# A change to a kernel

A Trainium2 kernel in raw Bass. Each change is traced through the code before it is run; then its result is given, and at the end why.

## The inputs

From the reference program:

~~~python
kernel_name = 'mk_prb_d1_jaxref_r4_d99979'
_drawn_inputs = setup_inputs
def setup_inputs(seed: int=0):
    np.random.seed(seed)
    _w = jnp.asarray
    def _L0_attn_setup():
        import math
        import jax, jax.numpy as jnp
        import numpy as np
        N_EMBD = 256
        N_HEAD = 16
        HEAD_DIM = N_EMBD // N_HEAD
        def alibi_slopes(n_heads):
            start = 2.0 ** (-2.0 ** (-(math.log2(n_heads) - 3)))
            return np.array([start * start ** i for i in range(n_heads)], dtype=np.float32)
        key = jax.random.key(seed)
        k1, k2, k3 = jax.random.split(key, 3)
        B, T, C = (2, 512, N_EMBD)
        x = jax.random.normal(k1, (B, T, C), dtype=jnp.float32)
        w_attn = jax.random.normal(k2, (3 * C, C), dtype=jnp.float32) * (1.0 / math.sqrt(C))
        w_proj = jax.random.normal(k3, (C, C), dtype=jnp.float32) * (1.0 / math.sqrt(C))
        return {'x': x, 'w_attn': w_attn, 'w_proj': w_proj}
    _L0_attn_in = _L0_attn_setup()
    def _L0_ffn_setup():
        import jax, jax.numpy as jnp
        import numpy as np
        K = 2
        CAP_FACTOR = 1.25
        key = jax.random.key(seed)
        ks = jax.random.split(key, 6)
        B, T, C, H, E = (8, 512, 256, 1024, 8)
        return {'x': jax.random.normal(ks[0], (B, T, C), dtype=jnp.float32), 'Wr': jax.random.normal(ks[1], (C, E), dtype=jnp.float32) * 0.02, 'W1': jax.random.normal(ks[2], (E, C, H), dtype=jnp.float32) * 0.02, 'b1': jax.random.normal(ks[3], (E, H), dtype=jnp.float32) * 0.02, 'W2': jax.random.normal(ks[4], (E, H, C), dtype=jnp.float32) * 0.02, 'b2': jax.random.normal(ks[5], (E, C), dtype=jnp.float32) * 0.02}
    _L0_ffn_in = _L0_ffn_setup()
    _d = {'L0_attn_x': _L0_attn_in['x'], 'L0_attn_w_attn': _L0_attn_in['w_attn'], 'L0_attn_w_proj': _L0_attn_in['w_proj'], 'L0_ffn_Wr': _L0_ffn_in['Wr'], 'L0_ffn_W1': _L0_ffn_in['W1'], 'L0_ffn_b1': _L0_ffn_in['b1'], 'L0_ffn_W2': _L0_ffn_in['W2'], 'L0_ffn_b2': _L0_ffn_in['b2']}
    _x0 = _d['L0_attn_x']
    _d['L0_attn_x'] = jax.random.normal(jax.random.fold_in(jax.random.key(seed), 1), (32, 512, 256), dtype=_x0.dtype)
    del _x0
    return _d
def setup_inputs(seed=0):
    import zlib
    import numpy as np
    out = dict(_drawn_inputs(seed))
    spreads = {}
    factors = {'L0_ffn_b1': 34.903, 'L0_ffn_b2': 8.0}
    for name, (base, spread) in spreads.items():
        noise = np.random.default_rng([zlib.crc32(name.encode()), seed]).standard_normal(out[name].shape)
        drawn = base * np.exp(spread * noise) if base else spread * noise
        out[name] = jnp.asarray(drawn.astype(out[name].dtype))
    for name, factor in factors.items():
        out[name] = (out[name] * factor).astype(out[name].dtype)
    return out
~~~

## The kernel

This version passes the check below. Parts that the changes do not touch are left out, as marked.

~~~python
from contextlib import ExitStack
import concourse.bass as bass
from concourse import mybir
F32 = mybir.dt.float32
F16 = mybir.dt.float16
BF16 = mybir.dt.bfloat16
U32 = mybir.dt.uint32
U16 = mybir.dt.uint16
I32 = mybir.dt.int32
ALU = mybir.AluOpType
ACT = mybir.ActivationFunctionType
AX = mybir.AxisListType
RMAX = bass.bass_isa.ReduceOp.max
P = 128
T, C = 512, 256
NT = T // P
NC = C // P
NH, HD = 16, 16
E, HF = 8, 1024
# ... lines 20 to 29 left out
HPG = 4
NG = NH // HPG
HALF = NH // 2
LEAD = 6
P_OFF = {0: 0, 1: 512, 3: 896, 2: 1024}
P_LEN = 1280
SCORE_UNITS = ((0,), (1, 3), (2,))
NU = len(SCORE_UNITS)
ROW_ALIBI, ROW_MAX = 64, 96
# ... lines 39 to 43 left out
def first_batch(b):
    return isinstance(b, int) and b == 0
def apart(eng):
    eng.nop(nofuse=True)
class Count:
    def __init__(self, before):
        self.before, self.n = before, 0
# ... lines 51 to 53 left out
def attention_phase(nc, top, x, waT, wpT, wr, c_mask, c_kbias, c_ident, c_ident32, c_maskT, xhl_dram, acc_dram,
                    qk_dram, logits, scales):
    NB = x.shape[0]
    x_v = x.rearrange("b (j p) c -> b p j c", p=P)
    with ExitStack() as ctx:
        def sb(name, shape, dt):
            return ctx.enter_context(nc.sbuf_tensor(name, shape, dt))
        def ps(name, shape, dt):
            return ctx.enter_context(nc.psum_tensor(name, shape, dt))
        def sem(name):
            return top.enter_context(nc.semaphore(name))
        def sc(n, lo=0, hi=P):
            return scales[lo:hi, n:n + 1]
        wa32 = sb("wa32", [P, NC, 3 * C], F32)
        wp32 = sb("wp32", [P, NC, C], F32)
        wr32 = sb("wr32", [P, NC, E], F32)
        wa = sb("wa", [P, 2, NC, 3 * C], F16)
        wp = sb("wp", [P, 2, NC, C], F16)
        wrs = sb("wrs", [P, NC, 2, E], F16)
        mask_q = sb("mask_q", [P, T], F32)
        ident = sb("ident", [P, P], F16)
        ident32 = sb("ident32", [P, P], F32)
        identb = sb("identb", [P, P], BF16)
        mask_k = sb("mask_k", [P, P], BF16)
        xin = sb("xin", [P, NT, C], F32)
        stats = sb("stats", [P, NT, 6], F32)
        mv = sb("mv", [P, NT, 2], F32)
        rstd = sb("rstd", [P, 4, NT], F32)
        xs = sb("xs", [P, NT, C], F32)
        xhl = sb("xhl", [P, NT, 2, C], F16)
        xT = sb("xT", [P, 2, NC, T], F16)
# ... lines 85 to 90 stand in the diff
        c_rows = sb("c_rows", [2 * HPG * NT, 2, P], F16)
        probs = sb("probs", [P, 2, HPG, P_LEN], F32)
        y_sums = sb("y_sums", [P, T], F32)
        y_rec = sb("y_rec", [P, NT, HPG], F32)
        y_nrm = sb("y_nrm", [P, NT, C], F32)
        y_hl = sb("y_hl", [P, 2, NT, C], F16)
        yT = sb("yT", [P, 2, NC, T], F16)
        x_res = sb("x_res", [P, NT, C], F32)
        acc = sb("acc", [P, NT, C], F32)
        ps_max = ps("ps_max", [P, 2, T], F32)
        ps_st = ps("ps_st", [P, 2, T], F32)
        ps_y = ps("ps_y", [P, T], F32)
        ps_c = ps("ps_c", [P, T], F32)
        ps_m = ps("ps_m", [P, 2, T], F32)
# ... lines 105 to 109 left out
        s_fill = sem("s_fill")
        s_kb = sem("s_kb")
        with nc.Block() as block:
            @block.sync
            def _(sp):
# ... lines 115 to 120 left out
                sp.wait_ge(s_fill, 3)
# ... lines 122 to 125 left out
            def _(dve):
# ... lines 127 to 149 left out
                dve.tensor_scalar(sc(A_INV), sc(A_POW), X_SCALE, None, ALU.mult).then_inc(s_sc, 1)
# ... lines 151 to 158 left out
                dve.tensor_scalar(sc(KS), sc(SQ), sc(A_INV), None, ALU.mult).then_inc(s_sc, 1)
                dve.wait_ge(s_sc, own.next())
                dve.tensor_scalar(sc(QS), sc(KS), HD ** -0.5, None, ALU.mult).then_inc(s_sc, 1)
# ... lines 162 to 169 left out
                dve.wait_ge(s_fill, 3)
                rows = slice(ROW_ALIBI, ROW_ALIBI + 3)
# ... lines 172 to 174 left out
            def _(pool):
                pool.memset(q_st[:], 0.0).then_inc(s_fill, 1)
                pool.memset(k_st[:], 0.0).then_inc(s_fill, 1)
                pool.wait_ge(s_fill, 2)
                pool.memset(k_st[ROW_MAX:ROW_MAX + 2], ROW_UP).then_inc(s_fill, 1)
                pool.wait_ge(s_fill, 3)
                pool.memset(v_ones[:], 1.0).then_inc(s_fill, 1)
# ... lines 182 to 184 left out
            def _(act):
                act.wait_ge(s_sc, 17)
                act.activation(wa[:, 0], wa32[:], ACT.Copy, scale=sc(A_POW)).then_inc(s_whi, 1)
                act.activation(wp[:, 0], wp32[:], ACT.Copy, scale=sc(P_POW)).then_inc(s_whi, 1)
                for c in range(NC):
                    act.activation(wrs[:, c, 0, :], wr32[:, c, :], ACT.Copy, scale=sc(R_POW)).then_inc(s_whi, 1)
# ... lines 191 to 193 left out
        guess_made = sem("guess_made")
        root_made = sem("root_made")
        xhl_split = sem("xhl_split")
        xhl_stored = sem("xhl_stored")
        t_ready = sem("t_ready")
        xt_hi = sem("xt_hi")
        xt_lo = sem("xt_lo")
        r_ready = sem("r_ready")
        r_kept = sem("r_kept")
        qk_ready = sem("qk_ready")
        qk_hi = sem("qk_hi")
# ... lines 205 to 210 stand in the diff
        m_done = sem("m_done")
        c_split = sem("c_split")
        c_turned = sem("c_turned")
        c_kept = sem("c_kept")
        c_in = [sem(f"c_in{g}") for g in range(NG)]
        st_ready = sem("st_ready")
        exp_done = sem("exp_done")
        pv_ready = sem("pv_ready")
        y_kept = sem("y_kept")
        y_turned = sem("y_turned")
        y_rec_made = sem("y_rec_made")
        y_normed = sem("y_normed")
        y_split = sem("y_split")
        yt_ready = sem("yt_ready")
        yt_hi = sem("yt_hi")
        yt_lo = sem("yt_lo")
        xr_landed = sem("xr_landed")
        p_ready = sem("p_ready")
        p_kept = sem("p_kept")
        acc_stored = sem("acc_stored")
        UNITS = NH * NT
        STU = NH * NU
# ... lines 233 to 243 left out
        with nc.Block() as block:
            @block.sync
            def _(sp):
# ... lines 247 to 250 left out
                def store_xhl(b):
                    sp.wait_ge(xhl_split, 2 * b + 2)
                    sp.dma_start(xhl_dram[b], xhl[:]).then_inc(xhl_stored, 16)
                def store_q(b, h):
                    sp.wait_ge(qk_lo, 4 * b + 2 * h + 1)
# ... lines 256 to 258 left out
                def store_k(b, h):
                    sp.wait_ge(qk_lo, 4 * b + 2 * h + 2)
# ... lines 261 to 263 left out
                def stack_qk(b, g):
                    if not first_batch(b):
                        sp.wait_ge(st_ready, STU * (b - 1) + (g + 1) * HPG * NU)
# ... lines 267 to 269 left out
                    for qk, stack in ((0, q_st), (1, k_st)):
                        rows = qk_dram[b, g // 2, qk].rearrange("n (d h) t -> (n d) h t", h=HALF)
                        sp.dma_start(stack[0:3 * HD, g * HPG:(g + 1) * HPG, :], rows[:, heads, :]
                                     ).then_inc(qk_stacked[g], 16)
                def rows_c(b, g):
                    sp.wait_ge(c_kept, 4 * b + g + 1)
                    for part in range(2):
                        n = HPG * NT
                        sp.dma_start(q_st[ROW_MAX + part:ROW_MAX + part + 1, g * HPG:(g + 1) * HPG, :]
                                     .rearrange("o h (t q) -> o (h t) q", q=P),
                                     c_rows[part * n:(part + 1) * n, g % 2, :]).then_inc(c_in[g], 16)
                def load_res(b):
                    if not first_batch(b):
                        sp.wait_ge(p_kept, 2 * b)
                    sp.dma_start(x_res[:], x_v[b]).then_inc(xr_landed, 16)
                def store_acc(b):
                    for n in range(2):
                        sp.wait_ge(p_kept, 2 * b + n + 1)
# ... lines 288 to 325 left out
                sp.wait_ge(xhl_stored, 16 * NB)
                sp.wait_ge(acc_stored, 32 * NB)
            @block.gpsimd
            def _(pool):
                def root(b):
# ... lines 331 to 333 left out
                    for step in range(4):
# ... lines 335 to 339 left out
                        apart(pool)
# ... lines 341 to 345 left out
                def split_x(b):
                    pool.wait_ge(xs_made, b + 1)
                    if not first_batch(b):
                        pool.wait_ge(t_ready, 2 * b)
                        pool.wait_ge(xhl_stored, 16 * b)
                    apart(pool)
                    pool.tensor_copy(xhl[:, :, 0, :], xs[:]).then_inc(xhl_split, 1)
                    pool.wait_ge(xhl_split, 2 * b + 1)
                    pool.tensor_tensor(xhl[:, :, 1, :], xs[:], xhl[:, :, 0, :], ALU.subtract).then_inc(xhl_split, 1)
                def split_y(b):
                    if not first_batch(b):
                        pool.wait_ge(yt_ready, 2 * b)
                    pool.wait_ge(y_normed, 4 * b + 4)
                    apart(pool)
# ... lines 360 to 366 stand in the diff
                        root(i + 2)
                        split_x(i + 2)
                for b in range(2):
                    root(b)
                    split_x(b)
                run_turns(pool, turn)
                split_y(NB - 1)
            @block.vector
            def _(dve):
                LN_STEPS = 2 * NT + 2
                def statistics(b):
                    dve.wait_ge(x_landed, 16 * (b + 1))
                    for j in range(NT):
                        dve.bn_stats(stats[:, j, :], xin[:, j, :]).then_inc(ln_own, 1)
                def guess(b):
                    own = Count(LN_STEPS * b + NT)
                    dve.wait_ge(ln_own, own.before)
                    apart(dve)
# ... lines 385 to 398 left out
                def scale_x(b):
                    dve.wait_ge(root_made, ROOT_STEPS * (b + 1))
                    if not first_batch(b):
                        dve.wait_ge(xhl_split, 2 * b)
# ... lines 403 to 406 left out
                def keep_xt(b):
                    dve.wait_ge(t_ready, 2 * b + 2)
                    dve.tensor_copy(xT[:, 1], ps_m[:, 1, :].bitcast(F16).rearrange("p (c t) -> p c t", c=NC)
                                    ).then_inc(xt_lo, 1)
                def keep_logits(b):
                    dve.wait_ge(r_ready, b + 1)
                    dve.tensor_reduce(logits[:, b], ps_m[:, 0, 0:NT * 2 * E].rearrange("p (j l e) -> p j e l", j=NT, l=2),
                                      AX.X, ALU.add).then_inc(r_kept, 1)
                def low_qk(b, n):
                    h, qk = n // 2, n % 2
                    dve.wait_ge(qk_hi, 4 * b + n + 1)
                    dve.scalar_tensor_tensor(qk_rows[:, h, qk, 1, :], ps_m[:, 1 - qk, :], sc(KS if qk else QS),
                                             qk_rows[:, h, qk, 0, :], ALU.mult, ALU.subtract).then_inc(qk_lo, 1)
                def maximum(b, h, qt):
                    g, j = h // HPG, h % HPG
                    dve.wait_ge(m_ready, UNITS * b + h * NT + qt + 1)
# ... lines 423 to 428 left out
                def negate(b, g):
                    dve.wait_ge(m_done, UNITS * b + (g + 1) * HPG * NT)
# ... lines 431 to 437 left out
                def normalise(b, g):
                    if g == 0 and not first_batch(b):
                        dve.wait_ge(y_split, 2 * b)
                    dve.wait_ge(y_turned, 4 * b + g + 1)
                    rows = ps_y[:].rearrange("p (t j s d) -> p t j s d", t=NT, j=HPG, s=2)
                    dve.reciprocal(y_rec[:], rows[:, :, :, 1, 0]).then_inc(y_rec_made, 1)
                    dve.wait_ge(y_rec_made, 4 * b + g + 1)
                    dve.scalar_tensor_tensor(
                        y_nrm[:, :, g * HPG * HD:(g + 1) * HPG * HD].rearrange("p t (j d) -> p t j d", j=HPG),
                        rows[:, :, :, 0, :], sc(Y_SC),
                        y_rec[:].rearrange("p t (j o) -> p t j o", o=1).to_broadcast([P, NT, HPG, HD]),
                        ALU.mult, ALU.mult).then_inc(y_normed, 1)
                def keep_yt(b):
                    dve.wait_ge(yt_ready, 2 * b + 2)
                    dve.tensor_copy(yT[:, 1], ps_m[:, 1, :].bitcast(F16).rearrange("p (c t) -> p c t", c=NC)
                                    ).then_inc(yt_lo, 1)
                def add_input(b, n):
                    if n == 0:
                        dve.wait_ge(xr_landed, 16 * (b + 1))
                        if not first_batch(b):
                            dve.wait_ge(acc_stored, 32 * b)
                    dve.wait_ge(p_ready, 2 * b + n + 1)
                    dve.scalar_tensor_tensor(acc[:, 2 * n:2 * n + 2], ps_m[:, 1 - n, :].rearrange("p (j c) -> p j c", c=C),
# ... lines 461 to 488 stand in the diff
                        head = ahead(i, h, front)
                        for qt in range(NT):
                            if qt == 2:
                                between(i, h, first, norm, front)
                            if head:
                                maximum(*head, qt)
                        if head and head[1] % HPG == HPG - 1:
                            negate(head[0], head[1] // HPG)
                statistics(0)
                guess(0)
                scale_x(0)
                statistics(1)
                guess(1)
                keep_xt(0)
                scale_x(1)
                keep_logits(0)
                for n in range(4):
                    low_qk(0, n)
# ... lines 507 to 514 left out
                add_input(NB - 1, 0)
                add_input(NB - 1, 1)
            @block.scalar
            def _(act):
                def keep_xt(b):
                    act.wait_ge(t_ready, 2 * b + 1)
                    act.activation(xT[:, 0], ps_m[:, 0, :].bitcast(F16).rearrange("p (c t) -> p c t", c=NC), ACT.Copy
                                   ).then_inc(xt_hi, 1)
                def keep_yt(b):
                    act.wait_ge(yt_ready, 2 * b + 1)
                    act.activation(yT[:, 0], ps_m[:, 0, :].bitcast(F16).rearrange("p (c t) -> p c t", c=NC), ACT.Copy
                                   ).then_inc(yt_hi, 1)
                def high_qk(b, n):
                    h, qk = n // 2, n % 2
                    act.wait_ge(qk_ready, 4 * b + n + 1)
                    if not first_batch(b):
                        act.wait_ge(qk_stored[h], 64 * b)
                    act.activation(qk_rows[:, h, qk, 0, :], ps_m[:, 1 - qk, :], ACT.Copy, scale=sc(KS if qk else QS)
                                   ).then_inc(qk_hi, 1)
# ... lines 534 to 543 stand in the diff
                        act.wait_ge(c_in[g - 2], 32 * (b + 1))
                    elif not first_batch(b):
                        act.wait_ge(c_in[g + 2], 32 * b)
                    act.activation(c_rows[:, g % 2, :], ps_c[0:2 * HPG * NT, 0:P // 2].bitcast(F16), ACT.Copy
                                   ).then_inc(c_kept, 1)
                def exps(b, h):
                    g, j = h // HPG, h % HPG
                    if j == 0 and (g >= 2 or not first_batch(b)):
                        act.wait_ge(pv_ready, 4 * b + g - 1)
                    for u in range(NU):
                        n = h * NU + u
                        act.wait_ge(st_ready, STU * b + n + 1)
                        size = min(T, P_LEN - u * T)
                        act.activation(probs[:, g % 2, j, u * T:u * T + size], ps_st[:, n % 2, 0:size], ACT.Exp,
                                       scale=sc(S_INV)).then_inc(exp_done, 1)
                def keep_y(b, g):
                    act.wait_ge(pv_ready, 4 * b + g + 1)
                    if g or not first_batch(b):
                        act.wait_ge(y_turned, 4 * b + g)
                    act.activation(y_sums[:], ps_y[:], ACT.Copy).then_inc(y_kept, 1)
                def turn(i, first=False, norm=True, front=True):
                    for h in range(NH):
                        head = ahead(i, h - 1, front)
# ... lines 567 to 654 stand in the diff
                        pe.wait_ge(qk_stacked[h // HPG], 32 * (b + 1))
                    if u >= 2 or not first_batch(b):
                        pe.wait_ge(m_done, UNITS * b + u - 1)
                    n = (qt + 1) * P
                    pe.matmul(ps_max[:, qt % 2, 0:n], q_st[0:K_MAXIMA, h, qt * P:n], k_st[0:K_MAXIMA, h, 0:n],
                              start=True, stop=True).then_inc(m_ready, 1)
                def turn_c(b, g):
                    pe.wait_ge(c_split, 2 * (4 * b + g) + 2)
                    if g >= 1 or not first_batch(b):
                        pe.wait_ge(c_kept, 4 * b + g)
                    pe.transpose(ps_c[0:2 * HPG * NT, 0:P // 2].bitcast(F16),
                                 c_hl[:, g % 2].rearrange("p l n -> p (l n)"), ident[:]).then_inc(c_turned, 1)
                def scores(b, h, u):
                    n = h * NU + u
                    if n % (HPG * NU) == 0:
                        pe.wait_ge(c_in[h // HPG], 32 * (b + 1))
                    if n >= 2 or not first_batch(b):
                        pe.wait_ge(exp_done, STU * b + n - 1)
                    for kt in SCORE_UNITS[u]:
                        at, size = P_OFF[kt] - u * T, T - kt * P
                        pe.matmul(ps_st[:, n % 2, at:at + size], k_st[0:K_SCORES, h, kt * P:(kt + 1) * P],
                                  q_st[0:K_SCORES, h, kt * P:T], start=True, stop=False, skip_group_check=True)
# ... lines 677 to 699 stand in the diff
                        for qt in range(NT):
                            if head:
                                score_maxima(*head, qt)
                            if qt == 0 and head_before and head_before[1] % HPG == HPG - 1:
# ... lines 704 to 751 stand in the diff
    N = NB * NT
    with ExitStack() as ctx:
        def sb(name, shape, dt):
            return ctx.enter_context(nc.sbuf_tensor(name, shape, dt))
        def sem(name):
            return top.enter_context(nc.semaphore(name))
        def sc(n):
            return scales[:, n:n + 1]
        stage = w2s[:].rearrange("p l k e n -> p (l k e n)").bitcast(F32).rearrange("p (e n) -> p e n", e=E)
        RING = 4
        ring = sb("ring", [P, RING, NC * HF], F32)
# ... lines 763 to 766 left out
        brow = sb("brow", [P, NB], F32)
# ... lines 768 to 773 left out
        before = sb("before", [P, NB, NT, E], BF16)
# ... lines 775 to 789 left out
        with nc.Block() as block:
# ... lines 791 to 819 left out
            def _(act):
                act.wait_ge(s_route, 1)
                act.activation(t1[:], t0[:], ACT.Exp, scale=sc(R_INV)).then_inc(s_exp, 1)
                act.wait_ge(s_pow, 1)
                for e in range(E):
                    act.activation(w1s[:, 0, :, e, :], stage[:, e].rearrange("p (c h) -> p c h", c=NC), ACT.Copy,
                                   scale=sc(W1_POW)).then_inc(s_hi, 1)
                act.wait_ge(s_c, 6 * 16)
                act.activation(b1s[:], b1s[:], ACT.Copy, scale=sc(H_POW)).then_inc(s_b1, 1)
                act.wait_ge(s_pow, 2)
                for e in range(E):
# ... lines 831 to 833 left out
                    act.activation(w2s[:, 0, :, e, :], ring[:, e % RING].rearrange("p (k n) -> p k n", k=NM), ACT.Copy,
                                   scale=sc(W2_POW)).then_inc(s_hi, 1)
# ... lines 836 to 847 left out
            def _(dve):
# ... lines 849 to 910 left out
                dve.scalar_tensor_tensor(sc(BOUND), sc(V_1), float(C), sc(V_B), ALU.mult, ALU.add).then_inc(s_own, 1)
# ... lines 912 to 975 left out
def expert_phase(nc, top, c_iota, xhl_dram, acc_dram, y_dram, out, scales, spare, pos_slot, weight,
                 row_of, w1s, w2s, b1s, b2b):
    NB = pos_slot.shape[1]
# ... lines 979 to 983 left out
    MH = NM // 2
    with ExitStack() as ctx:
        def sb(name, shape, dt):
            return ctx.enter_context(nc.sbuf_tensor(name, shape, dt))
        def ps(name, shape, dt):
            return ctx.enter_context(nc.psum_tensor(name, shape, dt))
        def sem(name):
            return top.enter_context(nc.semaphore(name))
        def sc(n):
            return scales[:, n:n + 1]
# ... lines 994 to 1025 left out
        with nc.Block() as block:
            @block.sync
            def _(sp):
# ... lines 1029 to 1076 left out
                sp.wait_ge(out_stored, 16 * NB)
                sp.wait_ge(o_stored, NTI * E * 16 * NQ)
            @block.gpsimd
            def _(pool):
                def high_h(q, e):
                    for n in range(NM // 2):
# ... lines 1083 to 1090 left out
                        at = n % 2 * 2
                        pool.tensor_copy(hs[:, n // 2, 0, at:at + 2], relu[:, at:at + 2]).then_inc(h_hi, 1)
# ... lines 1093 to 1118 left out
            def _(act):
# ... lines 1120 to 1127 left out
                def hidden(q, e):
                    for m in range(NM):
# ... lines 1130 to 1133 left out
                        act.activation(relu[:, m % 4], ps_h[:, (NM * e + m) % H_BANKS, 0:GS], ACT.Relu,
                                       bias=b1s[:, e, m:m + 1], scale=sc(UP_SC)).then_inc(relued, 1)
# ... lines 1136 to 1147 left out
            def _(dve):
# ... lines 1149 to 1165 left out
                def low_h(q, e, half):
                    for n in range(2 * half, 2 * half + 2):
                        dve.wait_ge(h_hi, NM // 2 * (E * q + e) + n + 1)
                        at = n % 2 * 2
                        dve.tensor_tensor(hs[:, half, 1, at:at + 2], relu[:, at:at + 2], hs[:, half, 0, at:at + 2],
                                          ALU.subtract).then_inc(h_lo, 1)
                def keep_y(q, e):
                    for t, (lo, hi) in enumerate(TILES):
                        u = NTI * (E * q + e) + t
                        dve.wait_ge(o_ready, u + 1)
                        if e or not first_batch(q):
                            dve.wait_ge(o_stored, NTI * 16 * (E * q + e))
                        dve.scalar_tensor_tensor(yo[0:hi - lo, t], ps_o[0:hi - lo, t, 0:C],
                                                 scales[0:hi - lo, DOWN_SC:DOWN_SC + 1], b2b[0:hi - lo, e],
                                                 ALU.mult, ALU.add).then_inc(o_kept, 1)
# ... lines 1181 to 1227 left out
            def _(pe):
                def dispatch(q, bb):
# ... lines 1230 to 1232 left out
                    for c in range(NC):
                        for part in range(2):
                            for half in range(2):
                                if c or part or bb or not first_batch(q):
                                    if part:
                                        pe.wait_ge(xb_hi, 4 * n + 2 * c + half + 1)
                                    else:
                                        pe.wait_ge(xb_lo, 4 * n + 2 * c + half - 1)
# ... lines 1241 to 1246 left out
                def up(q, e, half):
# ... lines 1248 to 1250 left out
                    for m in range(half * MH, (half + 1) * MH):
# ... lines 1252 to 1254 left out
                        terms = [(l, r, c) for c in range(NC) for l, r in ((0, 0), (1, 0), (0, 1))]
# ... lines 1256 to 1260 left out
                def down(q, e, half):
                    pe.wait_ge(h_lo, NM // 2 * (E * q + e) + 2 * (half + 1))
                    for t, (lo, hi) in enumerate(TILES):
# ... lines 1264 to 1266 left out
                        terms = [(l, r, k) for k in range(MH) for l, r in ((0, 0), (0, 1), (1, 0))]
# ... lines 1268 to 1287 left out
def program(nc, x, waT, wpT, wr, w1, b1T, w2, b2, c_mask, c_kbias, c_ident, c_ident32, c_maskT, c_tri, c_erank, c_erow, c_brow,
            c_iota, out):
    NB = x.shape[0]
    xhl_dram = nc.dram_tensor("xhl_scratch", [NB, P, NT, 2, C], F16, kind="Internal").ap()
    acc_dram = nc.dram_tensor("acc_scratch", [NB, P, NT, C], F32, kind="Internal").ap()
    qk_dram = nc.dram_tensor("qk_scratch", [NB, 2, 2, 3, P, T], F16, kind="Internal").ap()
# ... lines 1294 to 1313 left out
def constants(nb):
# ... lines 1315 to 1320 left out
    for _ in range(3):
        part = rest.astype(np.float16)
# ... lines 1323 to 1341 left out
def qkv_columns(w):
    import numpy as np
    qk = w[:2 * C].reshape(2, 2, HALF, HD, C).transpose(0, 1, 3, 2, 4).reshape(2 * C, C)
# ... lines 1345 to 1368 left out
~~~

## The check

Each version is built for the chip and then run in the instruction-level simulator with its race detector on. The run must end, and the outputs must be finite and agree with the reference within bounds. A version can fail by a data race, a semaphore race, a deadlock, NaN or inf, wrong values, a read of memory that it has not written, or a refusal by the build. The simulator fills memory that was never written with NaN and refuses most reads of bytes that still belong to an earlier tile. The race detector takes semaphore waits and drains, with what follows from them, as order. Queue order serves between TensorE's matmuls and transposes, except in the row-tile case below; on another engine it does not order a compute instruction's write after an earlier compute instruction's read, whatever the distance. It also counts as data races, when nothing orders them, two engines on one PSUM bank and 32-partition quadrant, reads included; two matmuls from different row tiles of one tiling mode into one bank and quadrant; and two Pool instructions in which different Q7 cores both read or both write the same 16 partitions, the cores being counted from each operand's start partition. A wait on an engine's compute instruction covers its earlier compute instructions. Most reads of SBUF or PSUM bytes last written under another tensor's name are refused, padding included.

## Change 1, to the kernel above

~~~diff
--- before.py
+++ after.py
@@ -85,6 +85,7 @@
         qk_rows = sb("qk_rows", [P, 2, 2, 2, T], F16)
         q_st = sb("q_st", [P, NH, T], F16)
         k_st = sb("k_st", [P, NH, T], F16)
+        v_next = sb("v_next", [P, NT, C], F32)
         v_ones = sb("v_ones", [P, NT, NH, 2 * HD], F32)
         maxima = sb("maxima", [P, 2, HPG * NT], F32)
         c_hl = sb("c_hl", [P, 2, 2, HPG * NT], F16)
@@ -205,6 +206,7 @@
         qk_lo = sem("qk_lo")
         v_ready = sem("v_ready")
         v_kept = sem("v_kept")
+        v_placed = sem("v_placed")
         qk_stored = [sem(f"qk_stored{h}") for h in range(2)]
         qk_stacked = [sem(f"qk_stacked{g}") for g in range(NG)]
         m_ready = sem("m_ready")
@@ -360,7 +362,15 @@
                     pool.tensor_copy(y_hl[:, 0], y_nrm[:]).then_inc(y_split, 1)
                     pool.wait_ge(y_split, 2 * b + 1)
                     pool.tensor_tensor(y_hl[:, 1], y_nrm[:], y_hl[:, 0], ALU.subtract).then_inc(y_split, 1)
+                def place_v(b):
+                    pool.wait_ge(v_kept, 2 * b + 2)
+                    if not first_batch(b):
+                        pool.wait_ge(pv_ready, 4 * b)
+                    apart(pool)
+                    pool.tensor_copy(v_ones[:, :, :, 0:HD], v_next[:].rearrange("p j (h d) -> p j h d", d=HD)
+                                     ).then_inc(v_placed, 1)
                 def turn(i, first=False, norm=True, front=True):
+                    place_v(i)
                     if not first:
                         split_y(i - 1)
                     if norm:
@@ -461,28 +471,28 @@
                                              sc(ACC_SC), x_res[:, 2 * n:2 * n + 2], ALU.mult, ALU.add
                                              ).then_inc(p_kept, 1)
                 def between(i, h, first, norm, front):
+                    if front:
+                        if h == 1:
+                            keep_xt(i + 1)
+                        if h == 3:
+                            keep_logits(i + 1)
+                        if h in (4, 5, 7, 8):
+                            low_qk(i + 1, (4, 5, 7, 8).index(h))
                     if not first:
-                        if h == 2:
+                        if h == 3:
                             normalise(i - 1, 3)
-                        if h == 8:
+                        if h == 10:
                             keep_yt(i - 1)
-                        if h in (10, 11):
-                            add_input(i - 1, h - 10)
-                    if front:
-                        if h == 3:
-                            keep_xt(i + 1)
-                        if h == 4:
-                            keep_logits(i + 1)
-                        if h in (4, 5, 6, 7):
-                            low_qk(i + 1, h - 4)
-                    if h in (6, 10, 14):
-                        normalise(i, (h - 6) // 4)
+                        if h in (12, 13):
+                            add_input(i - 1, h - 12)
+                    if h in (7, 12, 15):
+                        normalise(i, (7, 12, 15).index(h))
                     if norm:
+                        if h == 6:
+                            statistics(i + 2)
                         if h == 9:
-                            statistics(i + 2)
-                        if h == 11:
                             guess(i + 2)
-                        if h == 13:
+                        if h == 10:
                             scale_x(i + 2)
                 def turn(i, first=False, norm=True, front=True):
                     for h in range(NH):
@@ -534,10 +544,9 @@
                 def keep_v(b, n):
                     act.wait_ge(v_ready, 2 * b + n + 1)
                     if not first_batch(b):
-                        act.wait_ge(pv_ready, 4 * b)
-                    act.activation(v_ones[:, 2 * n:2 * n + 2, :, 0:HD].rearrange("p j h d -> p (j h) d"),
-                                   ps_m[:, 1 - n, :].rearrange("p (jh d) -> p jh d", d=HD), ACT.Copy, scale=sc(A_INV)
-                                   ).then_inc(v_kept, 1)
+                        act.wait_ge(v_placed, b)
+                    act.activation(v_next[:, 2 * n:2 * n + 2], ps_m[:, 1 - n, :].rearrange("p (j c) -> p j c", c=C),
+                                   ACT.Copy, scale=sc(A_INV)).then_inc(v_kept, 1)
                 def keep_c(b, g):
                     act.wait_ge(c_turned, 4 * b + g + 1)
                     if g >= 2:
@@ -567,88 +576,108 @@
                         if head and head[1] % HPG == HPG - 1:
                             keep_c(head[0], head[1] // HPG)
                         exps(i, h)
-                        if h == 0 and not first:
+                        if front:
+                            if h == 0:
+                                keep_xt(i + 1)
+                            if h in (3, 4, 6, 7):
+                                high_qk(i + 1, (3, 4, 6, 7).index(h))
+                            if h in (14, 15):
+                                keep_v(i + 1, h - 14)
+                        if h == 1 and not first:
                             keep_y(i - 1, 3)
-                        if h in (0, 1):
-                            keep_v(i, h)
-                        if front:
-                            if h == 2:
-                                keep_xt(i + 1)
-                            if h in (3, 4, 5, 6):
-                                if h == 4:
-                                    keep_y(i, 0)
-                                high_qk(i + 1, h - 3)
-                        elif h == 4:
-                            keep_y(i, 0)
-                        if h == 7 and not first:
+                        if h in (5, 10, 13):
+                            keep_y(i, (5, 10, 13).index(h))
+                        if h == 9 and not first:
                             keep_yt(i - 1)
-                        if h in (8, 12):
-                            keep_y(i, h // 4 - 1)
-                act.wait_ge(s_fill, 4)
                 keep_xt(0)
                 for n in range(4):
                     high_qk(0, n)
+                for n in range(2):
+                    keep_v(0, n)
                 keep_c(0, 0)
                 run_turns(act, turn)
                 keep_y(NB - 1, 3)
                 keep_yt(NB - 1)
             @block.tensor
             def _(pe):
-                def products(out, left, right):
+                def products(out, left, right, start, end):
                     terms = [(l, r, c) for c in range(NC) for l, r in ((0, 0), (1, 0), (0, 1))]
-                    for n, (l, r, c) in enumerate(terms):
+                    for n in range(start, end):
+                        l, r, c = terms[n]
                         last = pe.matmul(out, left(l, c), right(r, c), start=(n == 0), stop=(n == len(terms) - 1),
                                          skip_group_check=True)
                     return last
-                def transpose_rows(rows, part):
+                def row_products(bank, left, right, quarter):
+                    j, half = quarter // 2, quarter % 2
+                    return products(bank[:, j * C:(j + 1) * C], lambda l, c: left(l, c, j), right, 3 * half, 3 * half + 3)
+                def transpose_rows(rows, quarter):
+                    part, c = quarter // 2, quarter % 2
                     bank = ps_m[:, part, :].bitcast(F16).rearrange("p (c t) -> p c t", c=NC)
-                    for c in range(NC):
-                        for j in range(NT):
-                            last = pe.transpose(bank[:, c, j * P:(j + 1) * P], rows[:, j, c * P:(c + 1) * P], ident[:])
+                    for j in range(NT):
+                        last = pe.transpose(bank[:, c, j * P:(j + 1) * P], rows(part)[:, j, c * P:(c + 1) * P], ident[:])
                     return last
-                def transpose_x(b):
-                    if not first_batch(b):
+                def transpose_x(b, quarter):
+                    if quarter == 0 and not first_batch(b):
                         pe.wait_ge(v_kept, 2 * b)
-                    for part in range(2):
-                        pe.wait_ge(xhl_split, 2 * b + part + 1)
-                        transpose_rows(xhl[:, :, part], part).then_inc(t_ready, 1)
-                def router(b):
-                    pe.wait_ge(xt_hi, b + 1)
-                    pe.wait_ge(xt_lo, b + 1)
-                    for j in range(NT):
-                        for n in range(2 * NC):
-                            part, c = n // NC, n % NC
-                            last = pe.matmul(ps_m[:, 0, j * 2 * E:(j + 1) * 2 * E], xT[:, part, c, j * P:(j + 1) * P],
-                                             wrs[:, c].rearrange("p l e -> p (l e)"), start=(n == 0),
-                                             stop=(n == 2 * NC - 1), skip_group_check=True)
-                    last.then_inc(r_ready, 1)
-                def qk(b, n):
+                    if quarter % 2 == 0:
+                        pe.wait_ge(xhl_split, 2 * b + quarter // 2 + 1)
+                    last = transpose_rows(lambda part: xhl[:, :, part], quarter)
+                    if quarter % 2 == 1:
+                        last.then_inc(t_ready, 1)
+                def router(b, quarter):
+                    if quarter == 0:
+                        pe.wait_ge(xt_hi, b + 1)
+                        pe.wait_ge(xt_lo, b + 1)
+                    j = quarter
+                    for n in range(2 * NC):
+                        part, c = n // NC, n % NC
+                        last = pe.matmul(ps_m[:, 0, j * 2 * E:(j + 1) * 2 * E], xT[:, part, c, j * P:(j + 1) * P],
+                                         wrs[:, c].rearrange("p l e -> p (l e)"), start=(n == 0),
+                                         stop=(n == 2 * NC - 1), skip_group_check=True)
+                    if quarter == 3:
+                        last.then_inc(r_ready, 1)
+                def qk(b, n, quarter):
                     h, is_k = n // 2, n % 2
-                    if n >= 2:
+                    if quarter == 0 and n >= 2:
                         pe.wait_ge(qk_lo, 4 * b + n - 1)
-                    elif n == 1:
+                    if quarter == 0 and n == 1:
                         pe.wait_ge(r_kept, b + 1)
                     at = is_k * C + h * P
-                    products(ps_m[:, 1 - is_k, :], lambda l, c: wa[:, l, c, at:at + P], lambda r, c: xT[:, r, c, :]
-                             ).then_inc(qk_ready, 1)
-                def values(b, n):
-                    for j in (2 * n, 2 * n + 1):
-                        last = products(ps_m[:, 1 - n, (j % 2) * C:(j % 2 + 1) * C],
-                                        lambda l, c: xT[:, l, c, j * P:(j + 1) * P],
-                                        lambda r, c: wa[:, r, c, 2 * C:3 * C])
-                    last.then_inc(v_ready, 1)
-                def transpose_y(b, banks_free):
-                    pe.wait_ge(*banks_free)
-                    for part in range(2):
-                        pe.wait_ge(y_split, 2 * b + part + 1)
-                        transpose_rows(y_hl[:, part], part).then_inc(yt_ready, 1)
-                def project(b, n):
-                    pe.wait_ge(yt_hi, b + 1)
-                    pe.wait_ge(yt_lo, b + 1)
-                    for j in (2 * n, 2 * n + 1):
-                        last = products(ps_m[:, 1 - n, (j % 2) * C:(j % 2 + 1) * C],
-                                        lambda l, c: yT[:, l, c, j * P:(j + 1) * P], lambda r, c: wp[:, r, c, :])
-                    last.then_inc(p_ready, 1)
+                    last = products(ps_m[:, 1 - is_k, :], lambda l, c: wa[:, l, c, at:at + P], lambda r, c: xT[:, r, c, :],
+                                    (0, 2, 3, 5)[quarter], (2, 3, 5, 6)[quarter])
+                    if quarter == 3:
+                        last.then_inc(qk_ready, 1)
+                def values(b, n, quarter, first=False):
+                    if quarter == 0:
+                        if first:
+                            pe.wait_ge(qk_lo, 4 * b + 4)
+                        else:
+                            pe.wait_ge(p_kept, 2 * (b - 2) + n + 1)
+                    last = row_products(ps_m[:, 1 - n], lambda l, c, j: xT[:, l, c, (2 * n + j) * P:(2 * n + j + 1) * P],
+                                        lambda r, c: wa[:, r, c, 2 * C:3 * C], quarter)
+                    if quarter == 3:
+                        last.then_inc(v_ready, 1)
+                def transpose_y(b, front, quarter):
+                    if quarter == 0:
+                        if front:
+                            pe.wait_ge(qk_lo, 4 * (b + 2) + 4)
+                        elif b == NB - 1:
+                            pe.wait_ge(p_kept, 2 * b)
+                        else:
+                            pe.wait_ge(v_kept, 2 * (b + 2))
+                    if quarter % 2 == 0:
+                        pe.wait_ge(y_split, 2 * b + quarter // 2 + 1)
+                    last = transpose_rows(lambda part: y_hl[:, part], quarter)
+                    if quarter % 2 == 1:
+                        last.then_inc(yt_ready, 1)
+                def project(b, n, quarter):
+                    if quarter == 0:
+                        pe.wait_ge(yt_hi, b + 1)
+                        pe.wait_ge(yt_lo, b + 1)
+                    last = row_products(ps_m[:, 1 - n], lambda l, c, j: yT[:, l, c, (2 * n + j) * P:(2 * n + j + 1) * P],
+                                        lambda r, c: wp[:, r, c, :], quarter)
+                    if quarter == 3:
+                        last.then_inc(p_ready, 1)
                 def score_maxima(b, h, qt):
                     u = h * NT + qt
                     if u % (HPG * NT) == 0:
@@ -677,23 +706,50 @@
                         last = pe.matmul(ps_st[:, n % 2, at:at + P], identb[:], mask_k[:], start=False, stop=True,
                                          skip_group_check=True)
                     last.then_inc(st_ready, 1)
-                def weighted_sums(b, g):
-                    pe.wait_ge(exp_done, STU * b + (g + 1) * HPG * NU)
-                    if g == 0:
-                        pe.wait_ge(v_kept, 2 * (b + 1))
-                    if g >= 1 or not first_batch(b):
-                        pe.wait_ge(y_normed, 4 * b + g)
-                    for kt in range(NT):
-                        for j in range(HPG):
-                            last = pe.matmul(ps_y[32 * j:32 * j + 32, kt * P:T], v_ones[:, kt, g * HPG + j, :],
-                                             probs[:, g % 2, j, P_OFF[kt]:P_OFF[kt] + T - kt * P],
-                                             start=(kt == 0), stop=(kt == NT - 1), skip_group_check=True)
-                    last.then_inc(pv_ready, 1)
-                def turn_y(b, g):
-                    pe.wait_ge(y_kept, 4 * b + g + 1)
-                    for j in range(NT):
-                        last = pe.transpose(ps_y[:, j * P:(j + 1) * P], y_sums[:, j * P:(j + 1) * P], ident32[:])
-                    last.then_inc(y_turned, 1)
+                def weighted_sums(b, g, quarter):
+                    if quarter == 0:
+                        pe.wait_ge(exp_done, STU * b + (g + 1) * HPG * NU)
+                        if g == 0:
+                            pe.wait_ge(v_placed, b + 1)
+                        if g >= 1 or not first_batch(b):
+                            pe.wait_ge(y_normed, 4 * b + g)
+                    kt = quarter
+                    for j in range(HPG):
+                        last = pe.matmul(ps_y[32 * j:32 * j + 32, kt * P:T], v_ones[:, kt, g * HPG + j, :],
+                                         probs[:, g % 2, j, P_OFF[kt]:P_OFF[kt] + T - kt * P],
+                                         start=(kt == 0), stop=(kt == NT - 1), skip_group_check=True)
+                    if quarter == 3:
+                        last.then_inc(pv_ready, 1)
+                def turn_y(b, g, quarter):
+                    if quarter == 0:
+                        pe.wait_ge(y_kept, 4 * b + g + 1)
+                    j = quarter
+                    last = pe.transpose(ps_y[:, j * P:(j + 1) * P], y_sums[:, j * P:(j + 1) * P], ident32[:])
+                    if quarter == 3:
+                        last.then_inc(y_turned, 1)
+                def between(i, h, quarter, first, front):
+                    if front:
+                        if h == 0:
+                            transpose_x(i + 1, quarter)
+                        if h == 2:
+                            router(i + 1, quarter)
+                        if h in (3, 4, 6, 7):
+                            qk(i + 1, (3, 4, 6, 7).index(h), quarter)
+                        if h in (14, 15):
+                            values(i + 1, h - 14, quarter, first)
+                    if not first:
+                        if h == 1:
+                            weighted_sums(i - 1, 3, quarter)
+                        if h == 2:
+                            turn_y(i - 1, 3, quarter)
+                        if h == 9:
+                            transpose_y(i - 1, front, quarter)
+                        if h in (11, 12):
+                            project(i - 1, h - 11, quarter)
+                    if h in (5, 10, 13):
+                        weighted_sums(i, (5, 10, 13).index(h), quarter)
+                    if h in (6, 11, 14):
+                        turn_y(i, (6, 11, 14).index(h), quarter)
                 def turn(i, first=False, norm=True, front=True):
                     for h in range(NH):
                         head, head_before = ahead(i, h, front), ahead(i, h - 1, front)
@@ -704,48 +760,32 @@
                                 turn_c(head_before[0], head_before[1] // HPG)
                             if qt < NU:
                                 scores(i, h, qt)
-                        if h == 0 and not first:
-                            weighted_sums(i - 1, 3)
-                        if h == 1 and not first:
-                            turn_y(i - 1, 3)
-                        if h in (0, 1):
-                            values(i, h)
-                        if h in (4, 8, 12):
-                            weighted_sums(i, h // 4 - 1)
-                        if h in (5, 9, 13):
-                            turn_y(i, h // 4 - 1)
-                        if front:
-                            if h == 2:
-                                transpose_x(i + 1)
-                            if h == 3:
-                                router(i + 1)
-                            if h in (3, 4, 5, 6):
-                                qk(i + 1, h - 3)
-                        if not first:
-                            if h == 7:
-                                transpose_y(i - 1, (qk_lo, 4 * (i + 1) + 4) if front else (v_kept, 2 * (i + 1)))
-                            if h in (9, 10):
-                                project(i - 1, h - 9)
-                    if first:
-                        pe.wait_ge(qk_lo, 8)
-                    else:
-                        pe.wait_ge(p_kept, 2 * i)
-                transpose_x(0)
-                router(0)
+                            between(i, h, qt, first, front)
+                for quarter in range(4):
+                    transpose_x(0, quarter)
+                for quarter in range(4):
+                    router(0, quarter)
                 for n in range(4):
-                    qk(0, n)
+                    for quarter in range(4):
+                        qk(0, n, quarter)
+                for n in range(2):
+                    for quarter in range(4):
+                        values(0, n, quarter, first=True)
                 for h in range(LEAD):
                     for qt in range(NT):
                         score_maxima(0, h, qt)
                     if h == HPG:
                         turn_c(0, 0)
-                pe.wait_ge(qk_lo, 4)
                 run_turns(pe, turn)
-                weighted_sums(NB - 1, 3)
-                turn_y(NB - 1, 3)
-                transpose_y(NB - 1, (p_kept, 2 * NB - 2))
-                project(NB - 1, 0)
-                project(NB - 1, 1)
+                for quarter in range(4):
+                    weighted_sums(NB - 1, 3, quarter)
+                for quarter in range(4):
+                    turn_y(NB - 1, 3, quarter)
+                for quarter in range(4):
+                    transpose_y(NB - 1, False, quarter)
+                for n in range(2):
+                    for quarter in range(4):
+                        project(NB - 1, n, quarter)
 def routing_phase(nc, top, w1, b1T, w2, b2, c_tri, c_erank, c_erow, c_brow, logits, scales, pos_slot, weight, row_of,
                   w1s, w2s, b1s, b2b):
     NB = logits.shape[1]
~~~

### Trace

1. Hunks, in the diff's order.
- New SBUF tensor `v_next` [P, NT, C] F32 and new semaphore `v_placed`.
- Pool: new `place_v` copies `v_next` into `v_ones[..., 0:HD]`, and runs first in each turn.
- Vector `between`: new head numbers for `keep_xt`, `keep_logits`, `low_qk`, `normalise`, `keep_yt`, `add_input`, `statistics`, `guess`, `scale_x`.
- Scalar: `keep_v` writes `v_next`. Turn order is new, `s_fill` 4 is no longer waited, and `keep_v(0, n)` joins the prologue.
- Tensor: `products`, `transpose_*`, `router`, `qk`, `values`, `project`, `weighted_sums` and `turn_y` are cut into quarters. A new `between` places them, `values(i + 1)` moves to heads 14 and 15, and the end-of-turn waits go.

2. Space and operands. `v_next` adds 4*256*4 = 4096 bytes. The printed attention tensors then sum to about 154,000 bytes per partition, against about 208 KiB usable (the Trainium skill, SBUF page). `program` is left out, but its arguments to this phase are small. The Pool copy is SBUF to SBUF with shapes [128,4,16,16] on both sides; the destination's j and h strides (512 and 32) are regular. `keep_v` has PSUM [128,2,256] into `v_next[:, 2n:2n+2]`, the same shape. Pool touches no PSUM. All of it is legal.

3. Is the ones half of `v_ones` safe without `act.wait_ge(s_fill, 4)`? Scalar no longer writes `v_ones`. Pool does the memset and later the copy; between them `split_x(0)` waits on `xhl_split`, an increment of a later Pool instruction, which covers the memset. TensorE reads after `pe.wait_ge(v_placed, b + 1)`, an increment of a Pool instruction after the memset. Both halves are written and ordered.

4. `v_next` and `v_ones` reuse. Batch 0: `keep_v` brings `v_kept` to 2, `place_v(0)` waits for 2, and `v_placed` becomes 1. Turn 3: `keep_v(4, 0)` waits for `v_placed` 4, so the copy of batch 3 has read `v_next`. `place_v(4)` waits for `pv_ready` 16, which is `weighted_sums(3, 3)`, the last read of `v_ones` for batch 3. Waits on `v_placed` happen only at g == 0, and later groups follow on the same queue. Closed.

5. `ps_m` bank by bank, in turn i with b = i+1.
- h0: `transpose_x` writes bank 0, then bank 1, after `v_kept` 2b; both `keep_v` reads of batch i are finished.
- h2: `router` writes bank 0 after `xt_hi` and `xt_lo`.
- h3: `qk` 0 on bank 1, whose last reader, Vector `keep_xt`, is covered by `xt_lo`.
- h4: `qk` 1 on bank 0 after `r_kept`.
- h6, h7: banks 1 and 0 after `qk_lo` 4b+1 and 4b+2. Each `low_qk` has itself waited for `qk_hi`, so Scalar is covered too.
- h9: `transpose_y(i-1)` waits for `qk_lo` 4(i+1)+4, all four.
- h11, h12: `project` waits for both yt semaphores.
- h14, h15: `values` on bank 1-n waits for `p_kept` 2(i-1)+n+1, exactly the `add_input` that read that bank. In turn 0 it waits for `qk_lo` 8.

6. The ends of the bank chain. Last turn, `front` false: `transpose_y(NB-2)` waits for `v_kept` 2NB, the last `keep_v`. The tail `transpose_y(NB-1)` waits for `p_kept` 2NB-2, both adds of batch NB-2. The prologue `values(0, n)` waits for `qk_lo` 4. The removed end-of-turn waits therefore have replacements. No two engines meet in one bank.

7. Accumulation across quarters. `row_products` gives terms 0-2, 3-5 for j 0, then the same for j 1, with start only at n == 0. The start for j 1 clears the bank's written bits, yet j 0 is complete and its data stays (the Trainium skill, PSUM page). `qk` covers (0,2),(2,3),(3,5),(5,6), every term once. `weighted_sums` starts full width at kt 0 in each quadrant, and nothing else writes `ps_y` before kt 3. The matmuls interleaved between quarters use `ps_max`, `ps_st` or `ps_c`, other banks. Sums are unchanged.

8. xT and yT reuse. `values(i+1)` reads xT at h15; the next writers wait for `t_ready` of `transpose_x(i+2)`, later on TensorE. yT is likewise guarded by `yt_ready` after `project`. Closed.

9. `ps_y`, `y_sums`, `y_rec`. `weighted_sums(i,0)` at h5 waits for `y_normed` 4i, made at Vector h3 after `turn_y(i-1,3)` at h2. Group 1: PE h10 needs `y_normed` 4i+1 from Vector h7, after the turn at h6. Group 2: PE h13 needs Vector h12, after h11. Group 3: next h1 needs Vector h15, after h14. `keep_y` waits for `y_turned` 4b+g before rewriting `y_sums`. The next `reciprocal` is ordered after the old read of `y_rec` through `y_turned`, `pv_ready` and `y_normed`.

10. Deadlock on printed engines. Vector runs `between` at qt == 2, so TensorE can finish head h (its qt 3 maxima need only unit qt 1) but not begin head h+1's. Each Vector item must need TensorE work of head h or earlier: keep_xt 1 needs 0, logits 3 needs 2, low_qk 4,5,7,8 needs 3,4,6,7, keep_yt 10 needs 9, adds 12,13 need 11,12, normalise 3,7,12,15 needs 2,6,11,14. Scalar blocks at head h only on TensorE at head h, after its own `exps(i, h)`. `exps` at h8 needs `pv_ready` from h5, h12 from h10, and h4 from h1. All hold.

11. Pool order in turn i: `place_v(i)` needs PE h1, `split_y(i-1)` needs Vector h3, `root(i+2)` needs Vector `guess` at h9, and Vector `scale_x` at h10 needs that root. `split_x(i+2)` needs `xs_made` from h10 and is used at h0 of the next turn. The next `place_v` sits behind it and is needed at h5. No cycle.

12. Normalisation reuse. The order statistics, guess, scale is kept. `guess(b)` waits for `ln_own` of the newer statistics, which covers `scale_x(b-1)`; `scale_x` writes `xs` after `xhl_split` 2b. Lines 385 to 398 are left out and unchanged.

13. The sync queue's turn is left out. Could its order cycle with the new heads? `statistics(i + 2)` now comes at h6, before `low_qk` 2 and 3. A load of x(i+2) placed behind `store_k(i+1, 1)` would then never issue. `low_qk` 3 moves from h7 to h8, so `rows_c(i, 2)` behind that store would starve the scores of head 8. `add_input` moves from h11 to h13, which matters if `store_acc(i-1)` precedes `rows_c(i, 3)`. The deciding lines are not printed. The printed needs allow an order that works: row stores for the half-1 products are first needed in the next turn at h2.

14. Weighing. Every printed buffer, bank and count closes. The riskiest new access is the Pool write to `v_ones`, closed by `pool.wait_ge(pv_ready, 4 * b)` and TensorE's `v_placed` wait. What remains is a possible hang through the unseen sync order. The forecast is a pass, with deadlock as the main alternative.

Verdict before the run: it passes the check (chance of passing: 77 in 100).

### Result

The version passed the check.

## Why change 1 passed

A near version deadlocked:

~~~text
DeadlockException: Deadlock detected!
simulate(): machine quiescent with 12 timeline(s) still parked — deadlock:
  Core 0: PE waits for DVE, DVE waits for PE.
  The program has branches, so an instruction said to be still to come may never run.
  Core 0: PE is stuck at I-4026 (Matmult, kernel.py:607): yt_lo (Sem150) is 0 and must be >= 1. DVE I-1522 (TensorCopy, kernel.py:462) would add 1, but comes 4 instructions after I-1515, where DVE is stuck; 3 more instructions would add to it.
[cut]
~~~

From that version to this one:

~~~diff
--- before.py
+++ after.py
@@ -482,10 +482,10 @@
                         if h == 3:
                             normalise(i - 1, 3)
-                        if h == 11:
+                        if h == 10:
                             keep_yt(i - 1)
                         if h in (12, 13):
                             add_input(i - 1, h - 12)
-                    if h in (7, 11, 15):
-                        normalise(i, h // 4 - 1)
+                    if h in (7, 12, 15):
+                        normalise(i, (7, 12, 15).index(h))
                     if norm:
                         if h == 6:
@@ -586,7 +586,7 @@
                         if h == 1 and not first:
                             keep_y(i - 1, 3)
-                        if h in (5, 9, 13):
-                            keep_y(i, h // 4 - 1)
-                        if h == 10 and not first:
+                        if h in (5, 10, 13):
+                            keep_y(i, (5, 10, 13).index(h))
+                        if h == 9 and not first:
                             keep_yt(i - 1)
                 keep_xt(0)
@@ -743,12 +743,12 @@
                         if h == 2:
                             turn_y(i - 1, 3, quarter)
-                        if h == 10:
+                        if h == 9:
                             transpose_y(i - 1, front, quarter)
                         if h in (11, 12):
                             project(i - 1, h - 11, quarter)
-                    if h in (5, 9, 13):
-                        weighted_sums(i, h // 4 - 1, quarter)
-                    if h in (6, 10, 14):
-                        turn_y(i, h // 4 - 1, quarter)
+                    if h in (5, 10, 13):
+                        weighted_sums(i, (5, 10, 13).index(h), quarter)
+                    if h in (6, 11, 14):
+                        turn_y(i, (6, 11, 14).index(h), quarter)
                 def turn(i, first=False, norm=True, front=True):
                     for h in range(NH):
~~~

The tightest place is each result that Vector hands back to TensorE. Vector runs `between` only at `if qt == 2`, so before it come `maximum(*head, 0)` and `maximum(*head, 1)` of that head. TensorE starts its `between` at quarter 0, after only `score_maxima(*head, 0)`. A Vector result awaited at quarter 0 of head h must therefore come from Vector head h-1 or earlier.

In the near version `keep_yt(i - 1)` stood at h 11, and `project` quarter 0, with `pe.wait_ge(yt_lo, b + 1)`, also at h 11. TensorE held back `score_maxima(*head, 1)` while Vector wanted it before reaching the copy. The message shows this: PE waits for `yt_lo` 1, and the DVE TensorCopy comes 4 instructions after the one where DVE is stuck (likely `maximum` at qt 1; its wait is not printed in the message).

Here `if h == 10:` puts `keep_yt` one head earlier, and `transpose_y` at h 9 feeds it. The other hand-backs from Vector's `between` keep the gap: `xt_lo` 1 to 2, `r_kept` 3 to 4, `qk_lo` 4 to 6, 5 to 7 and 8 to 9, `p_kept` 12 to 14 and 13 to 15, `y_normed` 3 to 5, 7 to 10, 12 to 13 and 15 to the next 1. The rule comes from the code's queue order and the message.

On a chip. No chip run of this version is shown, and a pass in the simulator leaves that open.

The trace in hindsight. Two side statements are too narrow, without harm to the verdict. Step 7 lists only `ps_max`, `ps_st` and `ps_c` between the quarters, but at h 2, 6, 11 and 14 the quarters of `turn_y` write `ps_y` between those of the `ps_m` work, which is still another bank. Step 10 says that Scalar blocks only on TensorE, but `high_qk` also waits for `qk_stored[h]` and `keep_v` for Pool's `v_placed`. Steps 4, 5 and 9 carry most of the pass: buffer reuse, banks, and the `y_normed` hand-backs with their heads. Step 10 asks only whether Vector's needs are met by TensorE ("keep_yt 10 needs 9"). By that test the near version, keep_yt 11 needing 10, would also hold, although it deadlocked. The opposite need, `project` at h 11 on Vector's `yt_lo`, was never given a Vector head; step 5 says only that it "waits for both yt semaphores". Step 13 rested on the left-out sync turn; the pass settles that its order does not lock.

To carry over. When work is cut into quarters and interleaved on two in-order queues, check the waits both ways at quarter granularity: a result awaited at quarter 0 of a head cannot come from code the other engine runs at `qt == 2` of that same head, behind maxima still to be issued.
